# A change to a kernel

A Trainium2 kernel in raw Bass. Each change is traced through the code before it is run; then its result is given, and at the end why.

## The inputs

From the reference program:

~~~python
kernel_name = 'mk_gnn_preln_d4_gnn_r8_c96fd2'
~~~

The reference program's inputs, by name, type and shape:

~~~text
x: float32 [12500, 96]
src: int32 [200000]
dst: int32 [200000]
edge_attr_96: float32 [200000, 96]
L0_gnn_W0: float32 [2, 96, 96]
L0_gnn_b0: float32 [2, 96]
L0_gnn_W1: float32 [2, 96, 96]
L0_gnn_b1: float32 [2, 96]
L0_gnn_W2: float32 [2, 192, 96]
L0_gnn_b2: float32 [2, 96]
L1_gnn_W: float32 [96, 96]
L1_gnn_b: float32 [96]
L2_gnn_W1: float32 [96, 96]
L2_gnn_b1: float32 [96]
L2_gnn_W2: float32 [96, 96]
L2_gnn_b2: float32 [96]
L2_gnn_W3: float32 [96, 96]
L2_gnn_b3: float32 [96]
L3_gnn_Wm1: float32 [192, 96]
L3_gnn_bm1: float32 [96]
L3_gnn_Wm2: float32 [96, 96]
L3_gnn_bm2: float32 [96]
L3_gnn_Wu1: float32 [192, 96]
L3_gnn_bu1: float32 [96]
L3_gnn_Wu2: float32 [96, 96]
L3_gnn_bu2: float32 [96]
~~~

## The kernel

This version passes the check below. Parts that the changes do not touch are left out, as marked.

~~~python
from contextlib import ExitStack
import concourse.bass as bass
from concourse import mybir
F32 = mybir.dt.float32
I32 = mybir.dt.int32
I16 = mybir.dt.int16
BF16 = mybir.dt.bfloat16
FP8 = mybir.dt.float8e4
U8 = mybir.dt.uint8
ALU = mybir.AluOpType
ACT = mybir.ActivationFunctionType
AX = mybir.AxisListType.X
N, D = 12500, 96
E = 200000
NP, NJ = 125, 100
CH = 10
PAIRS = NJ // CH // 2
P = 128
TPG = 8
GE = P * TPG
GROUPS = -(-E // GE)
LAST = E - GE
MASKED = (GROUPS * GE - E) // TPG
WIN = 128
EXTRA = (N - 1) // WIN
DG = GROUPS // 2
DT = DG * TPG
DB = 50
MB, MR = 7, DT // 7
AC = 5
ACW = NJ // AC * WIN
KW = GE + 2 * P
FAR = -1.0e6
EPS = 1e-5
MULT_MAX = 16.0
SETUP_ROWS = 10
SETUP_EXTRA = SETUP_ROWS + 4 + 16 + 4
SETUP_TURNED = SETUP_EXTRA + 3
SETUP_KEYS = SETUP_TURNED + 6 + 1 + 4
SETUP_PLACES = SETUP_KEYS + 16
SETUP_ADDR = SETUP_PLACES + 9
SETUP_DONE = SETUP_ADDR + 7 + 2
DEGREES = SETUP_DONE + 4
EARLY, PLAIN = 12, 26
MG, ME, MIXED = 14, 8, 12
def mixed_order(groups, eights):
    order, done = [], 0
    for n in range(eights * TPG):
        order.append(("scatter", n))
        upto = -(-(n + 1) * groups // eights)
        order += [("gather", m) for m in range(done, upto)]
        done = upto
    return order
def build(nc, t, out):
    ctx = ExitStack()
    with ctx:
        def sb(name, shape, dt=F32):
            return ctx.enter_context(nc.sbuf_tensor(name, shape, dt))
        def sem(name):
            return ctx.enter_context(nc.semaphore(name))
        def dram(name, shape):
            return nc.dram_tensor(name, shape, F32, kind="Internal").ap()
# ... lines 63 to 70 left out
        amat = nc.dram_tensor("amat", (DB * P * NJ * WIN, 1), U8, kind="Internal").ap()
        amat_rows = amat.rearrange("(r n) a -> r (n a)", n=NJ * WIN)
        out_rows = out.rearrange("(p j) f -> p (j f)", j=NJ)
        AGG = sb("AGG", [D + 1, N + WIN])
        PARTS = sb("PARTS", [P, NJ * 3 * D], BF16)
        SRC = sb("SRC", [P, GROUPS * TPG], I32)
        REL = sb("REL", [P, GROUPS * TPG])
        G = sb("G", [P, 2, TPG, D + 1])
        IDX = sb("IDX", [P, 2, TPG], I32)
        QW = sb("QW", [P, 2, D])
        work = sb("work", [P, 11720])
        CW = CH * D
        XC = work[:, 0:CW]
        SQ = work[:, CW:2 * CW]
        H = [work[:, (2 + k) * CW:(3 + k) * CW] for k in range(2)]
        SW = CH * NP
        AGS = [work[0:D + 1, 4 * CW + k * SW:4 * CW + (k + 1) * SW] for k in range(2)]
        HTS = [work[0:D + 1, 4 * CW + (2 + k) * SW:4 * CW + (3 + k) * SW] for k in range(2)]
        QB = G[:, :, :, :].rearrange("p k i f -> p (k i f)")[:, 0:CW]
        R1 = work[:, 8840:9800]
        XL = [work[:, 9800 + k * CW:9800 + (k + 1) * CW] for k in range(2)]
        AB = [work[:, a:a + ACW // 4].bitcast(U8) for a in (2048, 3328, 4608, 8840, 10120)]
        DSB = work[:, 5888:5888 + 3 * D]
        KB = [work[:, 8840 + k * KW:8840 + (k + 1) * KW] for k in range(2)]
        JUNK = work[:, 2048:2048 + 3 * P // 2].bitcast(BF16)
        ZERO = work[:, 5408:5408 + ACW // 4].bitcast(U8)
        OH = [work[:, k * TPG * WIN:(k + 1) * TPG * WIN].rearrange("p (i w) -> p i w", i=TPG) for k in range(2)]
        ATTR = [work[:, 2048 + k * TPG * D:2048 + (k + 1) * TPG * D] for k in range(2)]
        OHT = work[:, 3584:3584 + GE]
        MSG = work[:, 4608:4608 + TPG * D].rearrange("p (i f) -> p i f", i=TPG)
        PRE = work[:, 5376:5376 + TPG * D].rearrange("p (i f) -> p i f", i=TPG)
        RT = work[0:D + 1, 4 * CW + 2 * SW:4 * CW + 2 * SW + GE]
        DSTI = work[:, 0:GROUPS * TPG].bitcast(I32)
        XTAB = work[:, 1600:1600 + 3 * GROUPS].rearrange("p (c g) -> p c g", c=3)
        XEQ = work[:, 2200:2200 + GROUPS]
        XM = work[:, 2400:2400 + GROUPS]
        XD = work[:, 2600:2600 + 4 * P].rearrange("p (c k) -> p c k", c=4)
        WR = work[:, 4 * CW:4 * CW + 11 * D].rearrange("p (c f) -> p c f", c=11)
        WTR = work[:, 4 * CW + 11 * D:4 * CW + 11 * D + 4 * P].rearrange("p (c k) -> p c k", c=4)
        MS, MD, MF0, MF1, MF2, MF3 = (work[:, 6300 + k * MB * P:6300 + (k + 1) * MB * P] for k in range(6))
        MT = work[:, 2048:2048 + 2 * DT].rearrange("p (c t) -> p c t", c=2)
        IOI = work[:, 3200:3200 + GROUPS + 1].bitcast(I32)
# ... lines 113 to 116 left out
        IOF = sb("IOF", [P, GROUPS])
        PCOL = sb("PCOL", [P, 1])
        SHIFT = sb("SHIFT", [P, P])
        XREL = sb("XREL", [P, TPG])
        col = sb("col", [P, 12])
        rowf = sb("rowf", [1, 4 * GROUPS])
        rowi = sb("rowi", [1, 2 * GROUPS], I32)
        XI = sb("XI", [1, 3 * P], I32)
        NX = sb("NX", [1, 1], I32)
        DEG = sb("DEG", [P, NJ])
        DINV = sb("DINV", [P, NJ])
        RDEG = sb("RDEG", [P, NJ])
# ... lines 129 to 132 left out
        KEYC = sb("KEYC", [P, DT])
        ADDR = sb("ADDR", [P, DT], I32)
        MULT = sb("MULT", [P, DT])
        SIDX = sb("SIDX", [P, 2, TPG], I32)
        SVAL = sb("SVAL", [P, 2, TPG], U8)
        SVALF = sb("SVALF", [P, 2, TPG])
        FAST = sb("FAST", [1, 1], I32)
        okrow = sb("okrow", [1, 8])
        W = sb("W", [P, 18 * D])
        BASE_I, LAST_I = rowi[:, 0:GROUPS], rowi[:, GROUPS:2 * GROUPS]
        C_ROW, CX_ROW, BASE_F, NE_ROW = (rowf[:, k * GROUPS:(k + 1) * GROUPS] for k in range(4))
        def wt(k, rows=D + 1, n=1):
            return W[0:rows, k * D:(k + n) * D]
# ... lines 146 to 154 left out
        PS = ctx.enter_context(nc.psum_tensor("PS", [P, 8, 512], F32))
# ... lines 156 to 210 left out
        s_zero = sem("s_zero")
# ... lines 212 to 218 left out
        s_scat = sem("s_scat")
        s_fast = sem("s_fast")
        s_zmem = sem("s_zmem")
# ... lines 222 to 231 left out
        TURN_B, Q_B, PRE_B, OUT_B = (0, 4), (2, 3), (5, 6), (1, 7)
        EWIN = PS[0:D, OUT_B[0], 4 * D:4 * D + WIN]
        HE = GE // 2
        PHASES = ["in", "l0a", "l0b", "l1", "l2a", "l2b", "l2c"]
        NCH = NJ // CH
        NONE = "the tables are built on the chip from destinations in range"
        def cols(view, j0, n=CH):
            return view[:, 0:N].rearrange("f (p j) -> f j p", j=NJ)[:, bass.ds(j0, n), :]
        def c3(ap):
            return ap[0:NP, :].rearrange("p (j f) -> p j f", f=D)
        def banks(b):
            return PS[0:NP, b:b + 2, 0:5 * D].rearrange("p b (j f) -> p b j f", f=D)
        def c4(ap):
            return ap[0:NP, :].rearrange("p (b j f) -> p b j f", b=2, f=D)
        def per_block(v):
            return v.rearrange("p (b j) -> p b j", b=2).unsqueeze(3).to_broadcast([NP, 2, 5, D])
        def per_block3(v):
            return v.unsqueeze(2).to_broadcast([NP, CH, D])
        def load(eng, etype, ap, hi):
            return nc.values_load(ap, engines=[etype], min_val=0, max_val=hi,
                                  skip_runtime_bounds_check_because=NONE)
        block = ctx.enter_context(nc.Block())
        ET = mybir.EngineType
        @block.sync
        def _(sp):
# ... lines 257 to 270 left out
            for dst, name in ((MS, "src"), (MD, "dst")):
                sp.dma_start(dst[0:MR, :].bitcast(I32).rearrange("r (b e) -> r b e", b=MB),
                             t[name][0:DT * P].rearrange("(b r e) -> r b e", b=MB, e=P)).then_inc(s_m, 16)
            row = lambda ap: ap.rearrange("(a f) -> a f", a=1)
            for l in range(2):
# ... lines 276 to 291 left out
            for k, name in enumerate(("L2_gnn_b1", "L2_gnn_b2", "L2_gnn_b3")):
                sp.dma_start(b_l2[k], row(t[name]).to_broadcast([P, D])).then_inc(s_w, 16)
            stores = [0]
            def node_stores(phase):
                b, m = phase * NCH, 1 + (PHASES[phase] in ("l0b", "l1"))
                with sp.Fori(0, PAIRS) as i:
                    for k in range(2):
                        c = i * 2 + k
                        sp.wait_ge(n_h, c + (b + 1))
                        sp.dma_start(table_rows[:, bass.ds(c * CW, CW)], H[k][0:NP, :]).then_inc(s_store, 16)
                        if m == 2:
                            sp.dma_start(xres[:, bass.ds(c * CW, CW)], XL[k][0:NP, :]).then_inc(s_store, 16)
                        sp.wait_ge(s_store, c * (16 * m) + (stores[0] + m) * 16)
                        sp.sem_inc(n_st, 1)
                stores[0] += m * NCH
# ... lines 307 to 311 left out
            sp.dma_start(keys[0, P:P + DT * P].rearrange("(b r e) -> r b e", b=MB, e=P),
                         MF1[0:MR, :].rearrange("r (b e) -> r b e", b=MB)).then_inc(s_key, 16)
            sp.wait_ge(s_key, 48)
            node_stores(0)
# ... lines 316 to 331 left out
            for phase in range(1, 6):
                node_stores(phase)
                b0 = (phase - 1) * DB
                with sp.If(fast > 0):
                    sp.wait_ge(n_lo, 2 + (phase + 1) * NCH)
                    sp.wait_ge(n_tr, 2 + NCH * max(0, phase - 2))
                    sp.wait_ge(s_scat, 16 * DT)
                    with sp.Fori(0, DB) as d:
                        for m in range(AC):
                            sp.wait_ge(d_mm, d * AC + (b0 * AC + m + 1))
                            sp.nop(nofuse=True)
                            sp.dma_start(AB[m], amat_rows[bass.ds(d * P, P), m * ACW:(m + 1) * ACW]
# ... lines 344 to 357 left out
            def attributes(row):
                return t["edge_attr_96"][bass.ds(row, GE), :].rearrange("(p i) f -> p (i f)", i=TPG)
            def edge_loads(g, row, k):
                sp.wait_ge(e_sum, g + 1)
                base = load(sp, ET.SP, BASE_I[0:1, bass.ds(g, 1)], N - 1)
                sp.dma_start(ATTR[k], attributes(row)).then_inc(e_attr[k], 16)
                sp.dma_start(QW[:, k, :], qtable[bass.ds(base, WIN), :]).then_inc(e_q[k], 16)
# ... lines 365 to 385 left out
        def _(pool):
# ... lines 387 to 398 left out
            pool.affine_select(out=ident[:, :], in_=ident[:, :], compare_op=ALU.not_equal, fill=1.0,
                               base=0, pattern=[[-1, P]], channel_multiplier=1).then_inc(s_const, 1)
            pool.wait_ge(s_dv, SETUP_ADDR)
            pool.tensor_tensor(ADDR[:, :], MT[:, 0, :].bitcast(I32), MT[:, 1, :].bitcast(I32), ALU.add
                               ).then_inc(s_addr, 1)
            pool.wait_ge(s_ready, 1)
            n_extra = load(pool, ET.Pool, NX[0:1, 0:1], EXTRA)
            def gather(k, i, done):
                pool.indirect_dma_start(G[:, k, i, 0:D], None, table,
                                        bass.IndirectOffsetOnAxis(ap=IDX[:, k, i:i + 1], axis=0)).then_inc(done, 16)
            def group(k, when, idx, done):
                pool.wait_ge(idx, when)
                pool.nop(nofuse=True)
                for i in range(TPG):
                    gather(k, i, done)
            def extras(a):
                with pool.If(n_extra > 0):
                    with pool.Fori(0, EXTRA) as j:
                        group(0, j + (a * EXTRA + 1), x_idx, x_rows[a // 4])
            def first_aggregation():
# ... lines 419 to 421 left out
                    for k in range(2):
                        group(k, i * 2 + (k + 1), a_idx, a_rows[0][k])
                def mixed(i, groups, eights):
                    for kind, n in mixed_order(groups, eights):
                        if kind == "gather":
                            g = n // TPG
                            if n % TPG == 0:
                                pool.wait_ge(a_idx, i * MG + (PLAIN + g + 1))
                                pool.nop(nofuse=True)
                            gather(g % 2, n % TPG, a_rows[0][g % 2])
                        else:
                            e = n // TPG
                            if n % TPG == 0:
                                pool.wait_ge(s_fill, i * ME + (e + 1))
                                pool.nop(nofuse=True)
                            if n:
                                pool.wait_ge(s_scat, i * (16 * TPG * ME) + 16 * n)
                                pool.nop(nofuse=True)
                            pool.indirect_dma_start(
                                amat, bass.IndirectOffsetOnAxis(ap=SIDX[:, e % 2, n % TPG:n % TPG + 1], axis=0),
                                SVAL[:, e % 2, n % TPG:n % TPG + 1], None).then_inc(s_scat, 16)
                    pool.wait_ge(s_scat, i * (16 * TPG * ME) + 16 * TPG * eights)
                    pool.nop(nofuse=True)
                pool.wait_ge(s_zero, 16 * DB)
                pool.nop(nofuse=True)
                with pool.Fori(0, MIXED) as i:
                    mixed(i, MG, ME)
                mixed(MIXED, GROUPS - PLAIN - MIXED * MG, DG - MIXED * ME)
                extras(0)
            def aggregation(a):
                pool.wait_ge(n_st, 2 + (a + 1) * NCH)
                pool.nop(nofuse=True)
                with pool.If(fast > 0):
                    with pool.Fori(0, DG // 2) as i:
                        for k in range(2):
                            group(k, i * 2 + ((a - 1) * DG + k + 1), f_idx, f_rows[k])
                with pool.Else():
                    with pool.Fori(0, GROUPS // 2) as i:
                        for k in range(2):
                            group(k, i * 2 + (a * GROUPS + k + 1), a_idx, a_rows[a // 4][k])
                    extras(a)
            def edge_network():
                pool.wait_ge(n_st, 2 + 7 * NCH)
                pool.nop(nofuse=True)
                with pool.Fori(0, GROUPS // 2) as i:
                    for k in range(2):
                        group(k, i * 2 + (k + 1), e_idx, e_rows[k])
                extras(6)
# ... lines 470 to 474 left out
                def load_x(c, k):
                    pool.wait_ge(n_st, c + (h0 + 1))
                    pool.nop(nofuse=True)
                    pool.dma_start(XL[k][0:NP, :], src[:, bass.ds(c * CW, CW)]).then_inc(n_xl[k], 16)
                def split(c, k):
                    if name == "fin":
                        return
                    parts = PARTS[0:NP, bass.ds(c * (3 * CW), 3 * CW)].rearrange("p (j m f) -> p j m f", m=3, f=D)
                    pool.wait_ge(n_hi, c + (h0 + 1))
                    pool.wait_ge(n_lo, c + (h0 + 2))
                    pool.nop(nofuse=True)
                    pool.tensor_tensor(c3(R1), c3(H[k]), parts[:, :, 0, :], ALU.subtract).then_inc(n_r1, 1)
                    pool.wait_ge(n_mid, c + (h0 + 1))
                    pool.nop(nofuse=True)
                    pool.tensor_tensor(parts[:, :, 2, :], c3(R1), parts[:, :, 1, :], ALU.subtract).then_inc(n_lo, 1)
# ... lines 490 to 509 left out
            fast = load(pool, ET.Pool, FAST[0:1, 0:1], 1)
            for a in range(1, 6):
                node(a)
                aggregation(a)
            node(6)
            edge_network()
            node(7)
        @block.scalar
        def _(act):
            act.sem_inc(n_ev, 1)
            act.sem_inc(n_rel, 1)
            act.sem_inc(n_hts, 1)
            act.wait_ge(s_const, 11)
            act.wait_ge(s_zmem, 1)
            def clear_block(d):
                act.dma_start(amat_rows[bass.ds(d * P, P), :].rearrange("p (m n) -> p m n", m=AC),
                              ZERO.unsqueeze(1).to_broadcast([P, AC, ACW])).then_inc(s_zero, 16)
            with act.Fori(0, EARLY) as d:
                clear_block(d)
            count = {"xc": 0, "ev": 0, "uns": 0}
            def aggregated(a):
                if a == 0:
                    act.wait_ge(a_acc, 2 + GROUPS)
                    with act.If(n_extra > 0):
                        act.wait_ge(x_acc, 1 + EXTRA)
                else:
                    with act.If(fast > 0):
                        act.wait_ge(f_acc, 2 + a * DG)
                        act.wait_ge(d_add, 1 + a * DB)
                    with act.Else():
                        act.wait_ge(a_acc, 2 + (a + 1) * GROUPS)
                        with act.If(n_extra > 0):
                            act.wait_ge(x_acc, 1 + (a + 1) * EXTRA)
            def node(phase):
# ... lines 544 to 549 left out
                def stage(c, k):
# ... lines 551 to 556 left out
                    if clear:
                        act.wait_ge(n_ags, c + (q0 + 1))
                        act.nop(nofuse=True)
                        act.activation(cols(AGG[0:D], c * CH), zcol[0:D, 0:1].unsqueeze(2).to_broadcast([D, CH, NP]),
                                       ACT.Copy).then_inc(n_cleared, 1)
                    if unsplit:
# ... lines 563 to 592 left out
                def second_part(c):
                    if name == "in":
                        clear_block(c + EARLY)
                    parts = PARTS[0:NP, bass.ds(c * (3 * CW), 3 * CW)].rearrange("p (j m f) -> p j m f", m=3, f=D)
                    act.wait_ge(n_r1, c + (h0 + 1))
                    act.nop(nofuse=True)
                    act.activation(parts[:, :, 1, :], c3(R1), ACT.Copy).then_inc(n_mid, 1)
# ... lines 600 to 613 left out
            def stage_input(v, k):
                act.wait_ge(n_uns, v)
                for b, n in ((0, 4), (1, 4), (2, 2)):
                    last = act.activation(HTS[k][0:D, 4 * b * NP:(4 * b + n) * NP], PS[0:D, 4 + b, 0:n * NP], ACT.Copy)
                last.then_inc(n_hts, 1)
            def index(g, k, when, used, done, first=0):
                act.wait_ge(used, when)
                act.nop(nofuse=True)
                act.activation(IDX[:, k, :], SRC[:, bass.ds(g * TPG + first * TPG, TPG)], ACT.Copy).then_inc(done, 1)
            def first_indices():
# ... lines 624 to 629 left out
                def fill(s, k, landed):
                    act.wait_ge(s_cnt, s * TPG + 24)
                    if landed is not None:
                        act.wait_ge(s_scat, landed)
                    act.nop(nofuse=True)
                    act.activation(SIDX[:, k, :].bitcast(I16), ADDR[:, bass.ds(s * TPG, TPG)].bitcast(I16), ACT.Copy)
                    act.activation(SVALF[:, k, :], MULT[:, bass.ds(s * TPG, TPG)], ACT.Copy).then_inc(s_val, 1)
                    act.wait_ge(s_val, s + 1)
                    act.nop(nofuse=True)
                    act.activation(SVAL[:, k, :].bitcast(FP8), SVALF[:, k, :], ACT.Copy, saturate=False).then_inc(s_fill, 1)
                def mixed(i, groups, eights):
                    index(i * MG + PLAIN, 0, i * MG + (PLAIN + 1), a_sum, a_idx)
                    for kind, n in mixed_order(groups, eights):
                        if kind == "gather" and n % TPG == 0 and n:
                            g = n // TPG
                            index(i * MG + (PLAIN + g), g % 2, i * MG + (PLAIN + g + 1), a_sum, a_idx)
                        if kind == "scatter" and n % TPG == 0:
                            e = n // TPG
                            fill(i * ME + e, e % 2, None if e == 0 else i * (16 * TPG * ME) + (
                                16 if e == 1 else 16 * TPG * (e - 1)))
# ... lines 650 to 653 left out
            def indices(a):
                with act.Fori(0, GROUPS // 2) as i:
                    for k in range(2):
                        index(i * 2 + k, k, i * 2 + (a * GROUPS + k + 1), a_sum, a_idx)
            def beside_dense(a):
                g0, b0 = (a - 1) * DG, (a - 1) * DB
                def copy_sums(d):
                    act.wait_ge(d_mm, d * AC + (b0 + 2) * AC)
                    act.activation(DSB, PS[:, 2, 0:3 * D], ACT.Copy).then_inc(d_cp, 1)
                for k in range(2):
# ... lines 664 to 670 left out
            def copy_turned(when, turned, done):
                act.wait_ge(turned, when)
                for b in range(2):
                    last = act.activation(OHT[:, b * HE:(b + 1) * HE], PS[:, TURN_B[b], :], ACT.Copy)
                last.then_inc(done, 1)
            def relu(v, pre, done):
                for b in range(2):
                    act.wait_ge(pre, v + (b + 1))
                    act.activation(RT[0:D, b * HE:(b + 1) * HE], PS[0:D, PRE_B[b], :], ACT.Relu,
                                   bias=bcols[:, 0:1]).then_inc(done, 1)
            def edge_network():
                index(0, 0, 2, e_sum, e_idx)
                index(1, 1, 2, e_sum, e_idx)
                copy_turned(1, e_turn, e_oht)
                with act.Fori(0, GROUPS // 2 - 1) as i:
                    for k in range(2):
                        g = i * 2 + k
                        relu(g * 2, e_pre, e_rel)
                        index(g + 2, k, g * 2 + 2, e_add, e_idx)
                        copy_turned(g + 2, e_turn, e_oht)
                relu(GROUPS * 2 - 4, e_pre, e_rel)
                copy_turned(GROUPS, e_turn, e_oht)
                relu(GROUPS * 2 - 2, e_pre, e_rel)
# ... lines 694 to 711 left out
            extras(0)
            act.wait_ge(s_dv, DEGREES)
            act.activation(DINV[0:NP, :], DEG[0:NP, :], ACT.Sqrt).then_inc(s_rt, 1)
            act.wait_ge(s_fast, 1)
# ... lines 716 to 728 left out
            act.wait_ge(s_w, 16 * 32)
            with act.Fori(0, PAIRS) as i:
                for k in range(2):
                    c = i * 2 + k
                    act.wait_ge(n_out, c + (6 * NCH + 1))
                    stage_input(c + (count["uns"] + 1), k)
                    act.wait_ge(n_hid, c + 1)
                    for b, n in ((0, 4), (1, 4), (2, 2)):
                        last = act.activation(HTS[k][0:D, 4 * b * NP:(4 * b + n) * NP], PS[0:D, 4 + b, 0:n * NP],
                                              ACT.Relu, bias=bcols[:, 1:2])
                    last.then_inc(n_rel, 1)
        @block.vector
        def _(dve):
            dve.sem_inc(n_read, 2)
            dve.sem_inc(a_acc, 2)
            dve.memset(work[:, 5408:5408 + ACW // 4], 0.0).then_inc(s_zmem, 1)
            dve.sem_inc(x_acc, 1)
            dve.sem_inc(n_pqc, 2)
            for s, v in ((e_acc, 2), (f_acc, 2), (d_add, 1), (s_cnt, 2 * TPG)):
                dve.sem_inc(s, v)
            steps = [0]
            def link(ins):
                steps[0] += 1
                ins.then_inc(s_dv, 1)
                dve.wait_ge(s_dv, steps[0])
            dve.wait_ge(s_const, 11)
            link(dve.tensor_copy(IOF[:, :], IOI[:, 0:GROUPS]))
            link(dve.tensor_copy(PCOL[:, :], IOI[:, GROUPS:GROUPS + 1]))
            dve.wait_ge(s_edges, 64)
            dve.wait_ge(s_rows, 64)
            link(dve.tensor_copy(REL[:, :], DSTI))
# ... lines 760 to 762 left out
            link(dve.tensor_copy(NE_ROW, LAST_I))
            link(dve.tensor_tensor_scan(C_ROW, ones[0:1, 0:1].to_broadcast([1, GROUPS]), NE_ROW, 0.0,
                                        ALU.mult, ALU.add))
            link(dve.tensor_tensor(CX_ROW, C_ROW, NE_ROW, ALU.subtract))
            link(dve.tensor_copy(NX[0:1, 0:1], C_ROW[:, GROUPS - 1:GROUPS]))
# ... lines 768 to 771 left out
            link(dve.tensor_tensor(REL[:, :].rearrange("p (g i) -> p g i", i=TPG),
                                   REL[:, :].rearrange("p (g i) -> p g i", i=TPG),
                                   XTAB[:, 2, :].unsqueeze(2).to_broadcast([P, GROUPS, TPG]), ALU.subtract))
            link(dve.memset(REL[0:MASKED, (GROUPS - 1) * TPG:GROUPS * TPG], FAR))
            gj, cx, gb, used, shift = (col[:, k:k + 1] for k in range(5))
            four = [col[:, 8 + k:9 + k] for k in range(4)]
            link(dve.tensor_scalar(XEQ, XTAB[:, 0, :], PCOL[:, 0:1], None, ALU.is_le))
            link(dve.reduce_sum(gj, XEQ, AX))
            link(dve.tensor_scalar(XEQ, IOF[:, :], gj, None, ALU.is_equal))
            link(dve.tensor_tensor(XM, XEQ, XTAB[:, 1, :], ALU.mult))
            link(dve.reduce_sum(cx, XM, AX))
            link(dve.tensor_tensor(XM, XEQ, XTAB[:, 2, :], ALU.mult))
            link(dve.reduce_sum(gb, XM, AX))
            link(dve.tensor_tensor(used, PCOL[:, 0:1], XTAB[:, 0, GROUPS - 1:GROUPS], ALU.is_lt))
# ... lines 786 to 812 left out
            link(dve.tensor_copy(f0, ms))
            link(dve.tensor_scalar(ms, md, 1023, None, ALU.bitwise_and))
            link(dve.tensor_copy(f1, ms))
            link(stt(out=f1, in0=f1, scalar=16384.0, in1=f0, op0=ALU.mult, op1=ALU.add))
            assert steps[0] == SETUP_KEYS
            link(dve.tensor_scalar(ms, f0, 0.01, None, ALU.mult))
            link(dve.tensor_copy(f2, ms))
            link(stt(out=f3, in0=f2, scalar=-float(NJ), in1=f0, op0=ALU.mult, op1=ALU.add))
            link(dve.tensor_scalar(f0, f3, 0.0, None, ALU.is_lt))
            link(dve.tensor_tensor(f2, f2, f0, ALU.subtract))
            link(stt(out=f3, in0=f0, scalar=float(NJ), in1=f3, op0=ALU.mult, op1=ALU.add))
            link(dve.tensor_scalar(f0, f3, float(NJ), None, ALU.is_ge))
            link(dve.tensor_tensor(f2, f2, f0, ALU.add))
            link(stt(out=f3, in0=f0, scalar=-float(NJ), in1=f3, op0=ALU.mult, op1=ALU.add))
            link(dve.tensor_scalar(ms, md, WIN - 1, None, ALU.bitwise_and))
            link(dve.tensor_copy(f0, ms))
            link(stt(out=f0, in0=f3, scalar=float(WIN), in1=f0, op0=ALU.mult, op1=ALU.add))
            link(stt(out=f0, in0=f2, scalar=float(NJ * WIN), in1=f0, op0=ALU.mult, op1=ALU.add))
            link(dve.tensor_scalar(ms, md, WIN.bit_length() - 1, None, ALU.arith_shift_right))
            link(dve.tensor_copy(f2, ms))
            link(dve.tensor_scalar(f2, f2, float(DB - 1), None, ALU.min))
            assert steps[0] == SETUP_PLACES
            for c, dst in enumerate((KEYC[:, :], MT[:, 0, :], MT[:, 1, :])):
                dve.wait_ge(s_pe, 5 + c)
                for b, (b0, b1) in enumerate(((0, 4), (4, MB))):
                    link(dve.tensor_copy(dst[:, b0 * MR:b1 * MR], PS[:, 2 * c + b, 0:(b1 - b0) * MR]))
            link(dve.tensor_scalar(MT[:, 1, :], MT[:, 1, :], float(P * NJ * WIN), None, ALU.mult))
            link(dve.tensor_copy(MT[:, 0, :].bitcast(I32), MT[:, 0, :]))
            link(dve.tensor_copy(MT[:, 1, :].bitcast(I32), MT[:, 1, :]))
            assert steps[0] == SETUP_ADDR
            gap, top, none, ok, mdeg = (okrow[:, k:k + 1] for k in range(5))
            link(dve.tensor_tensor(NE_ROW[:, 0:DG], BASE_F[:, 1:DG + 1], BASE_F[:, 0:DG], ALU.subtract))
            link(dve.reduce_max(gap, NE_ROW[:, 0:DG], AX))
            link(dve.tensor_scalar(gap, gap, 512.0, None, ALU.is_le))
            link(dve.tensor_scalar(top, BASE_F[:, DG:DG + 1], float(DB * WIN), None, ALU.is_lt))
            link(dve.tensor_scalar(none, C_ROW[:, GROUPS - 1:GROUPS], 0.0, None, ALU.is_equal))
            link(dve.tensor_tensor(ok, gap, top, ALU.mult))
            link(dve.tensor_tensor(ok, ok, none, ALU.mult))
            dve.wait_ge(s_addr, 1)
            dve.wait_ge(s_key, 48)
            for k in range(2):
                link(dve.memset(HTS[k][D:D + 1, :], 1.0))
            dve.sem_inc(s_ready, 1)
            assert steps[0] == SETUP_DONE
            count = {"chain": 0, "xc": 0, "tr": 0, "xl": 0}
            def node(phase):
                name = PHASES[phase] if phase < 7 else "fin"
                ch0, xc0, tr0 = count["chain"], count["xc"], count["tr"]
                q0, h0 = (phase - 1) * NCH, phase * NCH
                stats_n = {"in": 1, "l0a": 1, "l0b": 2, "l1": 1, "l2a": 0, "l2b": 0, "l2c": 1, "fin": 0}[name]
                turn = name in ("l1", "l2a", "l2b", "l2c")
                has_x = name in ("in", "l0b", "l1", "l2c", "fin")
                xl0 = count["xl"]
                chain_n = {"in": 3, "l0a": 3, "l0b": 7, "l1": 5, "l2a": 1, "l2b": 1, "l2c": 6, "fin": 0}[name]
                def chunk(i, k):
                    c = i * 2 + k
                    n = [0, 0]
                    def then(ins):
                        n[0] += 1
                        ins.then_inc(n_chain, 1)
                        dve.wait_ge(n_chain, c * chain_n + (ch0 + n[0]))
                    def stats(src, view):
# ... lines 875 to 877 left out
                        if view == 4:
                            then(dve.reduce_sum(mean.rearrange("p (b j) -> p b j", b=2), src, AX))
                        else:
                            then(dve.reduce_sum(mean, src, AX))
                        then(dve.tensor_scalar(mean, mean, -1.0 / D, None, ALU.mult))
                        if view == 4:
                            dve.tensor_tensor(c4(XC), src, per_block(mean), ALU.add).then_inc(n_xc, 1)
                        else:
                            dve.tensor_tensor(c3(XC), src, per_block3(mean), ALU.add).then_inc(n_xc, 1)
                        dve.wait_ge(n_sq, v)
                        dve.reduce_sum(st[1][0:NP, 0:CH], c3(SQ), AX).then_inc(n_var, 1)
                        dve.wait_ge(n_sd, v)
                        then(dve.reciprocal(st[3][0:NP, 0:CH], st[2][0:NP, 0:CH]))
                    def h_free():
                        dve.wait_ge(n_st, c + (h0 + 1))
                        dve.wait_ge(n_tr, c + (tr0 + 1) if turn else tr0 + 2)
                        dve.wait_ge(n_lo, c + (h0 + 1) if name != "fin" else h0 + 2)
# ... lines 895 to 902 left out
                    if name == "l0a":
                        stats(prod, 4)
                        h_free()
                        dve.tensor_tensor(c4(H[k]), prod, per_block(inv), ALU.mult).then_inc(n_h, 1)
                        dve.wait_ge(n_h, c + (h0 + 1))
                        dve.sem_inc(n_read, 1)
# ... lines 909 to 914 left out
                    else:
                        if name == "l0b":
                            stats(prod, 4)
                            dve.tensor_tensor(c4(XC), prod, per_block(inv), ALU.mult).then_inc(n_read, 1)
                        elif name == "l1":
                            dve.tensor_tensor(c4(XC), prod, per_block(RDEG[0:NP, bass.ds(c * CH, CH)]),
                                              ALU.mult).then_inc(n_read, 1)
                        elif name != "in":
                            dve.tensor_tensor(c4(XC), prod, per_block(dinv), ALU.mult).then_inc(n_read, 1)
                        if name != "in":
                            dve.wait_ge(n_read, c + (q0 + 3))
# ... lines 926 to 939 left out
                        dve.scalar_tensor_tensor(out=c3(H[k]), in0=c3(XC), scalar=0.0, in1=per_block3(scale),
                                                 op0=ALU.max, op1=ALU.mult).then_inc(n_h, 1)
                        dve.wait_ge(n_h, c + (h0 + 1))
                        if name == "l2c":
# ... lines 944 to 956 left out
            def one_hot(dst, rel):
                return dve.tensor_tensor(dst, IOF[:, 0:WIN].unsqueeze(1).to_broadcast([P, TPG, WIN]),
                                         rel.unsqueeze(2).to_broadcast([P, TPG, WIN]), ALU.is_equal)
            def accumulate(rows, base, sums):
                window = AGG[0:rows, bass.ds(base, WIN)]
                return dve.tensor_tensor(window, window, sums, ALU.add)
            def hidden_sum(k, v, q2e, done):
                for b in range(2):
                    dve.wait_ge(q2e, v + (b + 1))
                    dve.tensor_tensor(PRE[:, 4 * b:4 * b + 4, :],
                                      PS[:, Q_B[b], 0:4 * D].rearrange("p (i f) -> p i f", f=D),
                                      G[:, k, 4 * b:4 * b + 4, 0:D], ALU.add).then_inc(done, 1)
            def messages(k, v, outs, done):
                for b in range(2):
                    dve.wait_ge(outs, v + (b + 1))
                    dve.tensor_tensor(MSG[:, 4 * b:4 * b + 4, :],
                                      PS[:, OUT_B[b], 0:4 * D].rearrange("p (i f) -> p i f", f=D),
                                      ATTR[k][:, 4 * b * D:4 * (b + 1) * D].rearrange("p (i f) -> p i f", f=D),
                                      ALU.mult).then_inc(done, 1)
            def ready(a):
                dve.wait_ge(n_st, 2 + (a + 1) * NCH)
                dve.wait_ge(n_lo, 2 + (a + 1) * NCH)
                dve.wait_ge(n_tr, 2 + count["tr"])
                dve.wait_ge(n_ev, 1 + count["tr"])
                if a:
                    dve.wait_ge(n_cleared, {1: 1, 2: 2, 6: 3}.get(a, 2) * NCH)
            def make(g, k, when, used, done, first=0):
                dve.wait_ge(used, when)
                one_hot(OH[k], REL[:, bass.ds(g * TPG + first * TPG, TPG)]).then_inc(done, 1)
            def add(g, k, v, sums, accs, rows, net=False, first=0, dense=None):
                base = load(dve, ET.DVE, BASE_I[0:1, bass.ds(g + first, 1)], N - 1)
                dve.wait_ge(sums, v + 3)
                dve.wait_ge(accs, v + 2)
                if dense is not None:
                    dve.wait_ge(d_add, dense)
                accumulate(rows, base, EWIN if net else PS[0:rows, k, 0:WIN]).then_inc(accs, 1)
            def extras(a, rows, net=False):
# ... lines 994 to 1011 left out
            def first_aggregation():
                def values(i, k):
                    dve.wait_ge(s_kb[k], i * 16 + 16)
                    for n in range(TPG):
                        tile = i * (2 * TPG) + (k * TPG + n)
                        dve.wait_ge(s_cnt, tile + 2 * TPG)
                        dve.tensor_scalar(JUNK, KB[k][:, n * P:(n + 3) * P], KEYC[:, bass.ds(tile, 1)], None,
                                          ALU.is_equal, ALU.add, accum_out=MULT[:, bass.ds(tile, 1)]).then_inc(s_cnt, 1)
                ready(0)
                make(0, 0, 1, a_sum, a_oh)
# ... lines 1022 to 1040 left out
                    def add_block(d, v):
                        block_cols = AGG[0:D, bass.ds(d * WIN, WIN)]
                        dve.wait_ge(d_turn, d + (b0 + 1))
                        dve.wait_ge(f_acc, v + 2)
                        dve.wait_ge(d_add, d + (b0 + 1))
                        dve.tensor_tensor(block_cols, block_cols, PS[0:D, 3, 0:WIN], ALU.add).then_inc(d_add, 1)
                    def pair(i, last=False):
                        g = i * 2
                        add(g, 0, g + g0, f_sum, f_acc, D, first=DG, dense=i + (b0 + 1))
                        if not last:
                            make(g + 2, 0, g + (g0 + 3), f_sum, f_oh, first=DG)
                        add_block(i, g + (g0 + 1))
                        add(g + 1, 1, g + (g0 + 1), f_sum, f_acc, D, first=DG, dense=i + (b0 + 2))
                        if not last:
                            make(g + 3, 1, g + (g0 + 4), f_sum, f_oh, first=DG)
# ... lines 1056 to 1073 left out
            def edge_network():
                def hidden(g, k, pair):
                    dve.wait_ge(e_rows[k], pair * (16 * TPG) + 16 * TPG)
                    hidden_sum(k, g * 2, e_q2e, e_add)
                def message(g, k, pair):
                    dve.wait_ge(e_attr[k], pair * 16 + 16)
                    messages(k, g * 2, e_out, e_msg)
                ready(6)
                make(0, 0, 1, e_sum, e_oh)
                make(1, 1, 2, e_sum, e_oh)
                hidden(0, 0, 0)
                with dve.Fori(0, GROUPS // 2 - 1) as i:
                    for k in range(2):
                        g = i * 2 + k
                        message(g, k, i)
                        hidden(g + 1, 1 - k, i + k)
                        add(g, k, g, e_sum, e_acc, D, net=True)
                        make(g + 2, k, g + 3, e_sum, e_oh)
                message(GROUPS - 2, 0, GROUPS // 2 - 1)
                hidden(GROUPS - 1, 1, GROUPS // 2 - 1)
                add(GROUPS - 2, 0, GROUPS - 2, e_sum, e_acc, D, net=True)
                message(GROUPS - 1, 1, GROUPS // 2 - 1)
                add(GROUPS - 1, 1, GROUPS - 1, e_sum, e_acc, D, net=True)
                extras(6, D, net=True)
            node(0)
            n_extra = load(dve, ET.DVE, NX[0:1, 0:1], EXTRA)
            first_aggregation()
            dve.wait_ge(s_degl, 16)
            dve.wait_ge(s_cnt, DT + 2 * TPG)
            link(dve.reduce_max(col[:, 5:6], MULT[:, :], AX))
            link(dve.tensor_scalar(RDEG[0:NP, :], DEG[0:NP, :], 1.0, None, ALU.max))
            link(dve.reciprocal(RDEG[0:NP, :], RDEG[0:NP, :]))
            link(dve.tensor_scalar(DEG[0:NP, :], DEG[0:NP, :], 1.0, None, ALU.add))
            assert steps[0] == DEGREES
            dve.wait_ge(s_rt, 1)
            link(dve.reciprocal(DINV[0:NP, :], DINV[0:NP, :]))
            dve.wait_ge(s_pe, 8)
            link(dve.reduce_max(mdeg, PS[0:1, 7, 0:P], AX))
            link(dve.tensor_scalar(mdeg, mdeg, MULT_MAX, None, ALU.is_le))
            link(dve.tensor_tensor(ok, ok, mdeg, ALU.mult))
            link(dve.tensor_copy(FAST[:, :], ok))
            dve.sem_inc(s_fast, 1)
            fast = load(dve, ET.DVE, FAST[0:1, 0:1], 1)
            for a in range(1, 6):
                if a == 4:
                    dve.wait_ge(s_w, 16 * 32)
# ... lines 1120 to 1125 left out
        def _(pe):
            pe.sem_inc(n_out, 2)
            pe.sem_inc(n_tr, 2)
            for s, v in ((a_sum, 2), (e_sum, 2), (f_sum, 2), (d_mm, AC)):
                pe.sem_inc(s, v)
            pe.wait_ge(s_const, 11)
# ... lines 1132 to 1158 left out
                def unsplit(c):
                    pe.wait_ge(n_hts, c + (uns0 + 1))
                    for j in range(CH):
                        for m in range(3):
                            last = pe.matmul(PS[0:D, 4 + j // 4, (j % 4) * NP:(j % 4 + 1) * NP],
                                             PARTS[0:NP, bass.ds(c * (3 * CW) + (3 * j + m) * D, D)],
                                             identb[0:NP, 0:NP], start=(m == 0), stop=(m == 2))
                    last.then_inc(n_uns, 1)
                    pe.wait_ge(n_hts, c + (uns0 + 2))
# ... lines 1168 to 1235 left out
            def window_sums(k, rows, done):
                for i in range(TPG):
                    last = pe.matmul(PS[0:rows, k, 0:WIN], G[:, k, i, 0:rows], OH[k][:, i, :],
                                     start=(i == 0), stop=(i == TPG - 1))
                last.then_inc(done, 1)
            def turn_one_hots(k, done):
                for i in range(TPG):
                    last = pe.transpose(PS[:, TURN_B[i // 4], (i % 4) * P:(i % 4 + 1) * P], OH[k][:, i, :],
                                        ident[:, :])
                last.then_inc(done, 1)
            def q_to_edges(k, done):
                for i in range(TPG):
                    last = pe.matmul(PS[:, Q_B[i // 4], (i % 4) * D:(i % 4 + 1) * D], OHT[:, i * P:(i + 1) * P],
                                     QW[:, k, :], start=True, stop=True)
                    if i % 4 == 3:
                        last.then_inc(done, 1)
            def turn_hidden(v, added, done):
                for i in range(TPG):
                    if i % 4 == 0:
                        pe.wait_ge(added, v + (i // 4 + 1))
                    last = pe.transpose(PS[0:D, PRE_B[i // 4], (i % 4) * P:(i % 4 + 1) * P], PRE[:, i, :],
                                        ident[:, :])
                    if i % 4 == 3:
                        last.then_inc(done, 1)
            def edge_out(v, rel, done):
                for b in range(2):
                    pe.wait_ge(rel, v + (b + 1))
                    for i in range(4 * b, 4 * b + 4):
                        last = pe.matmul(PS[:, OUT_B[b], (i % 4) * D:(i % 4 + 1) * D], RT[:, i * P:(i + 1) * P],
                                         w_m2, start=True, stop=True)
                    last.then_inc(done, 1)
            def message_sums(k, v, msg, done):
                for i in range(TPG):
                    if i % 4 == 0:
                        pe.wait_ge(msg, v + (i // 4 + 1))
                    last = pe.matmul(EWIN, MSG[:, i, :], OH[k][:, i, :], start=(i == 0), stop=(i == TPG - 1))
                last.then_inc(done, 1)
            def group(k, v, landed, rows_sem, oh, sums, accs, rows):
                pe.wait_ge(oh, v + 1)
                pe.wait_ge(rows_sem, landed)
                pe.wait_ge(accs, v + 1)
                window_sums(k, rows, sums)
            def all_groups(a, rows):
                with pe.Fori(0, GROUPS // 2) as i:
                    for k in range(2):
                        group(k, i * 2 + (a * GROUPS + k), i * (16 * TPG) + (a % 4 * GROUPS // 2 + 1) * 16 * TPG,
                              a_rows[a // 4][k], a_oh, a_sum, a_acc, rows)
                with pe.If(n_extra > 0):
                    pe.wait_ge(a_acc, 2 + (a + 1) * GROUPS)
                    with pe.Fori(0, EXTRA) as j:
                        pe.wait_ge(x_oh, j + (a * EXTRA + 1))
                        pe.wait_ge(x_rows[a // 4], j * (16 * TPG) + (a % 4 * EXTRA + 1) * 16 * TPG)
                        window_sums(0, rows, x_sum)
            def with_dense(a):
                g0, b0 = (a - 1) * DG, (a - 1) * DB
                def gathered(i, k):
                    group(k, i * 2 + (g0 + k), i * (16 * TPG) + (g0 // 2 + 1) * 16 * TPG, f_rows[k], f_oh, f_sum,
                          f_acc, D)
                def dense(d, pieces, later=True):
                    for m in pieces:
                        pe.wait_ge(d_ld[m], d * 16 + (b0 + 1) * 16)
                        if m == 0 and later:
                            pe.wait_ge(d_cp, d + b0)
                        pe.nop(nofuse=True)
                        for jj in range(NJ // AC):
                            j = m * (NJ // AC) + jj
                            last = pe.matmul(PS[:, 2, 0:3 * D], AB[m][0:NP, jj * WIN:(jj + 1) * WIN].bitcast(FP8),
                                             PARTS[0:NP, j * 3 * D:(j + 1) * 3 * D], start=(j == 0),
                                             stop=(j == NJ - 1))
                        last.then_inc(d_mm, 1)
                def turn_sums(d):
                    pe.wait_ge(d_cp, d + (b0 + 1))
                    pe.wait_ge(d_add, d + (b0 + 1))
                    for m in range(3):
                        last = pe.matmul(PS[0:D, 3, 0:WIN], DSB[:, m * D:(m + 1) * D], ident[:, :],
                                         start=(m == 0), stop=(m == 2))
                    last.then_inc(d_turn, 1)
                pe.wait_ge(n_lo, 2 + (a + 1) * NCH)
                pe.wait_ge(n_read, 2 + a * NCH)
                dense(0, range(AC), later=False)
                with pe.Fori(0, DG // 2) as i:
                    gathered(i, 0)
                    turn_sums(i)
                    dense(i + 1, range(3))
                    gathered(i, 1)
                    dense(i + 1, range(3, AC))
                turn_sums(DB - 1)
            def edge_network():
                def q_part(g, k, pair):
                    pe.wait_ge(e_oht, g + 1)
                    pe.wait_ge(e_q[k], pair * 16 + 16)
                    q_to_edges(k, e_q2e)
                def group(g, k, pair, last=False):
                    turn_hidden(g * 2, e_add, e_pre)
                    if not last:
                        pe.wait_ge(e_oh, g + 2)
                        turn_one_hots(1 - k, e_turn)
                    pe.wait_ge(e_acc, g + 2)
                    edge_out(g * 2, e_rel, e_out)
                    if not last:
                        q_part(g + 1, 1 - k, pair + k)
                    message_sums(k, g * 2, e_msg, e_sum)
                pe.wait_ge(e_oh, 1)
                turn_one_hots(0, e_turn)
                q_part(0, 0, 0)
                with pe.Fori(0, GROUPS // 2 - 1) as i:
                    for k in range(2):
                        group(i * 2 + k, k, i)
                group(GROUPS - 2, 0, GROUPS // 2 - 1)
                group(GROUPS - 1, 1, GROUPS // 2 - 1, last=True)
                with pe.If(n_extra > 0):
                    pe.wait_ge(e_acc, 2 + GROUPS)
                    with pe.Fori(0, EXTRA) as j:
                        pe.wait_ge(x_oh, j + (6 * EXTRA + 1))
                        turn_one_hots(0, x_turn)
                        pe.wait_ge(x_oht, j + 1)
                        pe.wait_ge(x_ld, j * 32 + 32)
                        q_to_edges(0, x_q2e)
                        turn_hidden(j * 2, x_add, x_pre)
                        edge_out(j * 2, x_rel, x_out)
                        message_sums(0, j * 2, x_msg, x_sum)
            all_groups(0, D + 1)
            pe.wait_ge(s_dv, DEGREES)
            pe.transpose(PS[0:1, 7, 0:P], col[:, 5:6], ident[:, :]).then_inc(s_pe, 1)
            pe.wait_ge(s_fast, 1)
            fast = load(pe, ET.PE, FAST[0:1, 0:1], 1)
# ... lines 1362 to 1370 left out
_INS = ["x", "src", "dst", "edge_attr_96", "L0_gnn_W0", "L0_gnn_b0", "L0_gnn_W1", "L0_gnn_b1", "L0_gnn_W2",
# ... lines 1372 to 1374 left out
def kernel(**inputs):
# ... lines 1376 to 1381 left out
    for name in _INS:
        a = _np.ascontiguousarray(inputs[name])
        arrays[f"in_{name}_dram"] = a
        tensors[name] = nc.dram_tensor(f"in_{name}_dram", a.shape, _mybir.dt.from_np(a.dtype),
                                       kind="ExternalInput").ap()
    out = nc.dram_tensor("out_0_dram", (N, D), F32, kind="ExternalOutput").ap()
# ... lines 1388 to 1391 left out
~~~

## The check

Each version is built for the chip and then run in the instruction-level simulator with its race detector on. The run must end, and the outputs must be finite and agree with the reference within bounds. A version can fail by a data race, a semaphore race, a deadlock, NaN or inf, wrong values, a read of memory that it has not written, or a refusal by the build. The simulator fills memory that was never written with NaN and refuses most reads of bytes that still belong to an earlier tile.

## Change 1, to the kernel above

~~~diff
--- before.py
+++ after.py
@@ -434,8 +434,8 @@
                             if n % TPG == 0:
                                 pool.wait_ge(s_fill, i * ME + (e + 1))
                                 pool.nop(nofuse=True)
-                            if n:
-                                pool.wait_ge(s_scat, i * (16 * TPG * ME) + 16 * n)
+                            if n > 1:
+                                pool.wait_ge(s_scat, i * (16 * TPG * ME) + 16 * (n - 1))
                                 pool.nop(nofuse=True)
                             pool.indirect_dma_start(
                                 amat, bass.IndirectOffsetOnAxis(ap=SIDX[:, e % 2, n % TPG:n % TPG + 1], axis=0),
~~~

### Trace

1. Inventory. There is one hunk, in Pool's `mixed`, scatter branch. The guard `if n:` becomes `if n > 1:`, and the threshold falls from `i * (16 * TPG * ME) + 16 * n` to `... + 16 * (n - 1)`. It touches semaphore `s_scat`, the DRAM buffer `amat`, and the slot reads of `SIDX` and `SVAL`. No shape, bank or operand changes.

2. Constants. GE = 1024 and GROUPS = 196, so DG = 98 and DT = 784. MIXED = 12 trips with ME = 8 give 64 scatters each, 768 in all. The last call has eights = 98 - 96 = 2, so 16 more, and 784 = DT. The final wait of a trip, `i * (16 * TPG * ME) + 16 * TPG * eights`, is unchanged: 1024 for i = 0, 2048 for i = 1.

3. Old order, i = 0. Scatter 0 is issued; before scatter 1 there is a wait for 16, before scatter 2 for 32, before scatter 63 for 1008. Each threshold is the full total of all scatters issued so far, so at most one scatter is in flight.

4. New order, i = 0. Scatter 0 needs `s_fill` >= 1 and is issued. At n = 1 neither the fill wait (n % TPG is 1) nor the `s_scat` wait is executed, so scatter 1 is issued at once. `mixed_order` puts gathers between them: upto = ceil(1 * 14 / 8) = 2, so gathers 0 and 1. Gather 0 waits on `a_idx`, which Act's `index` raises from `a_sum`; gather 1 waits on nothing. None of these waits concerns `s_scat`.

5. Can scatters 0 and 1 touch the same memory? Both name the destination `amat` whole, with run-time offsets from `SIDX[:, 0, 0:1]` and `SIDX[:, 0, 1:2]`. The offsets come from `ADDR`, built from src and dst. Repeated edges in neighbouring tiles give the same byte; the count in `values` compares a tile with `KB[k][:, n * P:(n + 3) * P]`, three tiles of keys, so duplicates across adjacent tiles are expected by the kernel itself. Nothing in the lines makes the two sets of addresses disjoint.

6. Does the common Pool queue order them? The Trainium skill's DMA page says two DMAs through the same engine or queue are not ordered for writes, and nothing orders DMAs across the 16 engines; the completion semaphore is the available ordering. The removed wait was that ordering. Two writes to `amat` are therefore unordered from n = 1 on every schedule. Equal values for duplicates would protect the numbers, not the ordering.

7. Middle trip, i = 5: base 5120. Scatter 30 waits for 5120 + 464 = 5584, which is 29 scatters of that trip, while scatter 29 is unawaited. The same overlap holds. Last trip, n = 63: wait 62 * 16, with scatter 62 in flight. At the trip's end the full wait drains both, so overlap does not cross trips.

8. Second question: what meets the wait at n = 2? The threshold is 16, with scatters 0 and 1 both in flight and both adding 16 to `s_scat`. The DMA page warns that early engine completions of a later DMA can fill the count of an earlier one. So the value 16 may come from mixed increments. That is a semaphore race too, and it first exists at n = 2.

9. Act's `fill` is also affected. For e = 1 it waits for `landed` = 16 (i = 0) and fills slot 1. Slot 1 has no earlier scatter reads in flight in this trip, since the former trip drained. For e = 2, landed = 128 and slot 0 is overwritten. Previously at 128 only scatter 7 or earlier could have contributed until scatter 7 was complete. Now scatter 8 may be issued after 112, so its increments can fill 128 while scatter 7 still reads `SIDX[:, 0, 7:8]`. This is a possible read-write hazard, after the earlier ones.

10. Clears against scatters: `pool.wait_ge(s_zero, 16 * DB)` stands before the first `mixed`, unchanged. The dense loads wait for `s_scat` >= 16 * DT = 12544, the complete total, so they stay ordered. Deadlock is excluded on this path: each new threshold is lower than the old one, and the total increments are equal. Lines around `first_indices` are left out and are not needed for this.

11. Weighing. The unordered pair of writes into `amat` comes first, at scatter 1 of trip 0, before any wait on a shared partial count is executed. The semaphore race at n = 2 is a close second and could be reported instead if scatter destinations are compared by their actual bytes. Values would probably stay right. The forecast is a data race.

Verdict before the run: it fails with a data race (chance of passing: 5 in 100).

### Result

The version failed with a semaphore race.

~~~text
SemaphoreRace: Pool (I-1082) waits for semaphore $178 s_scat >= 16, which can be met by Pool (I-1055) (incremented it to 16) and also by Pool (I-1070) (incremented it to 32): on hardware the wait may pass after either.
~~~

## Trying a fix

Step 8 found this fault: Pool (I-1082) is its wait before scatter 2, and (I-1055) and (I-1070) are scatters 0 and 1. Alternating scatters need separate counters, with Pool relaying landed scatters to `s_scat`, so Act and SP keep their thresholds; step 9's hazard closes too.

~~~diff
--- before.py
+++ after.py
@@ -218,4 +218,5 @@
         s_val = sem("s_val")
         s_scat = sem("s_scat")
+        s_pair = [sem("s_pair0"), sem("s_pair1")]
         s_fast = sem("s_fast")
         s_zmem = sem("s_zmem")
@@ -436,11 +437,15 @@
                                 pool.nop(nofuse=True)
                             if n > 1:
-                                pool.wait_ge(s_scat, i * (16 * TPG * ME) + 16 * (n - 1))
+                                pool.wait_ge(s_pair[n % 2], i * (8 * TPG * ME) + 16 * (n // 2))
+                                pool.sem_inc(s_scat, 16)
                                 pool.nop(nofuse=True)
+                            q = (2 * (n % TPG) + 1) % (TPG + 1)
                             pool.indirect_dma_start(
-                                amat, bass.IndirectOffsetOnAxis(ap=SIDX[:, e % 2, n % TPG:n % TPG + 1], axis=0),
-                                SVAL[:, e % 2, n % TPG:n % TPG + 1], None).then_inc(s_scat, 16)
-                    pool.wait_ge(s_scat, i * (16 * TPG * ME) + 16 * TPG * eights)
-                    pool.nop(nofuse=True)
+                                amat, bass.IndirectOffsetOnAxis(ap=SIDX[:, e % 2, q:q + 1], axis=0),
+                                SVAL[:, e % 2, q:q + 1], None).then_inc(s_pair[n % 2], 16)
+                    for k in range(2):
+                        pool.wait_ge(s_pair[k], i * (8 * TPG * ME) + 8 * TPG * eights)
+                        pool.sem_inc(s_scat, 16)
+                        pool.nop(nofuse=True)
                 pool.wait_ge(s_zero, 16 * DB)
                 pool.nop(nofuse=True)
~~~

Each `s_pair` counter has one scatter outstanding, and `s_scat` rises only in Pool's order to the same 16 * DT. Tile order 1, 3, 5, 7, 0, 2, 4, 6 keeps neighbouring tiles, where repeated edges may share bytes of `amat`, out of flight together. The remaining risks are a race detector that compares `amat` whole, a repeat farther apart than one tile, and two more semaphores. Chance of passing: 77 in 100.

The patched version passed the check.

The run confirms that the separate counters and Pool's relay pass the check; it was not run on a chip. The patch cures the fault and keeps two scatters in flight. It gives up the tile order, and `s_scat` now rises only when Pool reaches a later wait, so Act's `fill` can learn of a landing later. The order 1, 3, 5, 7, 0, 2, 4, 6 was not tested alone, so its need is unproven.

## Why change 1 failed

With two DMAs in flight whose increments nothing orders, a partial count on their shared semaphore identifies neither: the Trainium skill's DMA page says a later DMA's early engine completions can fill an earlier one's count. `if n:` with `16 * n` protected these lines by waiting for every issued increment.

A chip could give wrong results (not run): by step 9's arithmetic, `SVAL[:, 0, 7:8]` too may be overwritten under scatter 7, sending wrong bytes to `amat`.

The trace in hindsight. Step 8 reached the reported fault with the right numbers; the ranking in step 11 failed. It put the `amat` writes first because they come one scatter earlier.

Step 5 never established that they overlap. It says "Nothing in the lines makes the two sets of addresses disjoint", which shows possibility only. Each scatter writes the elements picked by `SIDX`, filled from `ADDR`, and two of them meet only if their tiles yield an equal address, as a repeated edge does. The edge data are not printed. Step 6 is right that the two writes are unordered "on every schedule"; step 11 turned that missing order into a conflict. Step 7 also left out the trip's base, `i * (16 * TPG * ME)`, in its figure `62 * 16` for the last trip; the overlap it describes still holds.

The ambiguous wait needs no data: it follows from the loop alone, so it was the certain fault. Step 11 itself named it as a possible report if destinations are compared by their actual bytes.

Step 9's slot hazard stands on the page's arithmetic, and it covers `SVAL` as well as `SIDX`. The patched version keeps the overlapping scatters but closes the slot hazard: Pool raises `s_scat` only after a scatter has fully landed, so Act's `landed` thresholds again name complete scatters.

To carry over. When a change lets a second DMA start before the first is awaited on a shared semaphore, check the next wait below the issued total for mixed increments. Rank that above an indexed-write overlap that depends on unseen data, and follow other engines' waits on the same count to the buffers they refill.
